# A change to a kernel

A Trainium2 kernel in raw Bass. Each change is traced through the code before it is run; then its result is given, and at the end why.

## The kernel

This version passes the check below. Parts that the changes do not touch are left out, as marked.

~~~python
from contextlib import ExitStack
import concourse.bass as bass
from concourse import mybir
F32 = mybir.dt.float32
F32R = mybir.dt.float32r
BF16 = mybir.dt.bfloat16
ALU = mybir.AluOpType
ACT = mybir.ActivationFunctionType
AX = mybir.AxisListType.X
P = 128
D = 128
B = 4
T = 1024
TILES = T // P
NT = B * TILES
BANK = 512
MASKED = -1.0e30
LN_EPS = 1e-5
class Core:
    def __init__(self, nc, ctx):
        self.nc, self.ctx = nc, ctx
        self.x = ctx.enter_context(nc.sbuf_tensor("x_resident", [P, NT, D], F32))
        self.ident = ctx.enter_context(nc.sbuf_tensor("ident", [P, P], F32))
        self.ident_bf = ctx.enter_context(nc.sbuf_tensor("ident_bf", [P, P], BF16))
        self.minus_half = ctx.enter_context(nc.sbuf_tensor("minus_half", [P, 2 * TILES], F32))
        self.one = ctx.enter_context(nc.sbuf_tensor("one", [P, 1], F32))
        self.bank = ctx.enter_context(nc.psum_tensor("banks", [P, 8, BANK], F32))
        self.keep = ctx.enter_context(nc.sbuf_tensor("keep", [P, 4], F32))
        self.x_in = [nc.alloc_semaphore(name=f"x_in{b}") for b in range(B)]
        self.passed = nc.alloc_semaphore(name="passed")
        self.stage = ""
    def sem(self, name):
        return self.nc.alloc_semaphore(name=f"{self.stage}_{name}")
    def sbuf(self, stage_ctx, name, shape, dtype=F32):
        return stage_ctx.enter_context(self.nc.sbuf_tensor(f"{self.stage}_{name}", shape, dtype))
# ... lines 36 to 48 left out
    core.stage = "load"
# ... lines 50 to 71 left out
    STEPS = 2 * TILES
    def __init__(self, core, ctx, name="ln"):
        self.core = core
        self.stats = core.sbuf(ctx, f"{name}_stats", [P, TILES, 6])
        self.moments = core.sbuf(ctx, f"{name}_moments", [P, TILES, 2])
        self.rstd = core.sbuf(ctx, f"{name}_rstd", [P, TILES])
        self.padded = core.sbuf(ctx, f"{name}_padded", [P, TILES])
        self.steps = core.sem(f"{name}_steps")
        self.padded_ready = core.sem(f"{name}_padded_ready")
        self.scaled = core.sem(f"{name}_scaled")
    def moments_of(self, dve, it):
        before = it * self.STEPS
# ... lines 84 to 94 left out
    nc, x, bank = core.nc, core.x, core.bank
    core.stage = "causal"
    scale = float(D) ** -0.5
    s_ = core.sem
    w_in, mask_made = s_("w_in"), s_("mask_made")
# ... lines 100 to 104 left out
    chunks = T // BANK
# ... lines 106 to 108 left out
        sb = lambda name, shape, dtype=F32: core.sbuf(ctx, name, shape, dtype)
# ... lines 110 to 115 left out
        top, shift, total, inverse = (sb("top", [P, TILES]), sb("shift", [P, TILES]), sb("total", [P, TILES]),
                                      sb("inverse", [P, TILES]))
# ... lines 118 to 277 left out
class Heads:
    GROUP = 4
    SLOTS = 3
    def __init__(self, core, ctx, name, heads, kind):
        nc = core.nc
        self.core, self.name, self.heads, self.kind = core, name, heads, kind
# ... lines 284 to 288 left out
        self.rows = sum(self.pairs) * self.width
        self.span = min(n for n in (32, 64, 128) if n >= self.rows + 2)
        self.per_tile = min(2, P // self.span)
        self.slabs = self.GROUP // self.per_tile
# ... lines 293 to 295 left out
        self.q_parts = nc.dram_tensor(f"{name}_q_parts", shape, dram_kind, kind="Internal").ap()
        self.k_parts = nc.dram_tensor(f"{name}_k_parts", shape, dram_kind, kind="Internal").ap()
        core.stage = name
# ... lines 299 to 301 left out
        self.k_stack = core.sbuf(ctx, "k_stack", [P, self.SLOTS, self.slabs, T], kind)
# ... lines 303 to 314 left out
        for part in range(self.parts):
            dst = dram[b * self.groups:(b + 1) * self.groups, :, :, part].rearrange("g s h e t -> (g s h) e t")
            sp.dma_start(dst, self.plain(self.cuts[n][:, b % 2, part, :])).then_inc(self.parts_out[b % 2], 16)
    def load(self, sp, n):
        b, k = n // self.groups, n % self.SLOTS
        sp.wait_ge(self.parts_out[b % 2], (b // 2 + 1) * 32 * self.parts)
        for h in range(self.per_tile):
            at = h * self.span
            for a, count in enumerate(self.pairs):
                end = at + count * self.width
                src = self.k_parts[n, :, h, 0:count].rearrange("s c e t -> (c e) s t")
                sp.dma_start(self.plain(self.k_stack[at:end, k]), src).then_inc(self.qk_in[k], 16)
                src = self.q_parts[n, :, h, a].rearrange("s e t -> e s t")
                for c in range(count):
                    rows = slice(at + c * self.width, at + (c + 1) * self.width)
                    sp.dma_start(self.plain(self.q_stack[rows, k]), src).then_inc(self.qk_in[k], 16)
                at = end
# ... lines 332 to 335 left out
def project_stage(core, hd, w, masked):
    nc, x, bank = core.nc, core.x, core.bank
    core.stage = hd.name + "_p"
    s_ = core.sem
    w_in, counted, factored, both_made, grow_made = (
        s_("w_in"), s_("counted"), s_("factored"), s_("both_made"), s_("grow_made"))
    normed, grown, biased, pads_set, ones_set = (
        s_("normed"), s_("grown"), s_("biased"), s_("pads_set"), s_("ones_set"))
# ... lines 344 to 346 left out
    kept, widened = s_("kept"), s_("widened")
    chunks = T // BANK
# ... lines 349 to 353 left out
    with ExitStack() as ctx:
        sb = lambda name, shape, dtype=F32: core.sbuf(ctx, name, shape, dtype)
# ... lines 356 to 370 left out
        with nc.Block() as block:
# ... lines 372 to 502 left out
            def _(act):
                def ones(dst, shape):
                    source = core.ident[:, 0:1].unsqueeze(2).broadcast_to([P] + shape)
                    return act.activation(dst, source, ACT.Identity, bias=core.one[:], scale=0.0)
                def copy_turned(b):
                    for c in range(chunks):
                        act.wait_ge(turned, b * chunks + (c + 1))
                        wait_past(act, projected, (b - 1) * 6)
                        dst = h_t[:, b % 2, cols(c)]
                        if masked:
                            act.activation(dst, bank[:, c, :], ACT.Identity, bias=norm_b[:],
                                           scale=norm_w[:]).then_inc(ht_copied, 1)
                        else:
                            act.activation(dst, bank[:, c, :], ACT.Copy).then_inc(ht_copied, 1)
                def grow_rows(b):
                    act.wait_ge(widened, (b + 1) * OTHERS)
                    act.wait_ge(normed, (b + 1) * TILES)
                    for i in range(TILES):
                        row = x[:, b * TILES + i, :]
                        act.activation(row, row, ACT.Identity, bias=fall[:, b, i:i + 1],
                                       scale=grow[:, b, i:i + 1]).then_inc(grown, 1)
                def cut_high(b, n):
                    wait_past(act, parts_out[b % 2], b // 2 * 32 * hd.parts)
                    for c in range(chunks):
                        act.wait_ge(projected, b * 6 + (2 * n + c + 1))
                        dst, src = parts[n][:, b % 2, 0, cols(c)], bank[:, 2 + 2 * n + c, :]
                        if masked:
                            act.activation(dst, src, ACT.Identity, bias=(q_bias, k_bias)[n][:]).then_inc(high_cut, 1)
                        else:
                            act.activation(dst, src, ACT.Copy).then_inc(high_cut, 1)
                def cut_second(b, n):
                    act.wait_ge(rest_cut, 4 * b + 2 * n + 2)
                    act.activation(parts[n][:, b % 2, 1, :], rest[:, n, :], ACT.Copy).then_inc(second_cut, 1)
                def fill_pads(b):
                    pads = hd.values[:, b * hd.groups:(b + 1) * hd.groups].rearrange(
                        "p g i (j r) -> p (g i j) r", r=32)[:, :, hd.width:32]
                    ones(pads, [hd.groups * TILES * hd.GROUP, 32 - hd.width]).then_inc(pads_set, 1)
                def keep_rows(weight):
# ... lines 541 to 546 stand in the diff
                        keep_rows(weight)
                copy_turned(0)
                if masked:
                    keep_rows(wv)
# ... lines 551 to 559 stand in the diff
                    if b + 1 < B:
# ... lines 561 to 602 left out
def attend_stage(core, hd):
    nc, bank = core.nc, core.bank
    core.stage = hd.name + "_a"
    s_ = core.sem
    G, W, T2 = hd.GROUP, hd.width, T // 2
    scale = float(D) ** -0.5
    LOADS, SLOTS, qk_in = hd.LOADS, hd.SLOTS, hd.qk_in
    q_stack, k_stack = hd.q_stack, hd.k_stack
# ... lines 611 to 615 left out
    RING, ITEMS, PAIRS = 3, 32, 16
# ... lines 617 to 628 left out
        sb = lambda name, shape, dtype=F32: core.sbuf(ctx, name, shape, dtype)
        halves = sb("halves", [P, 2, 4, G])
        top = sb("top", [P, 4, G])
        shift = sb("shift", [P, 4, 2, G], BF16)
# ... lines 633 to 828 left out
    nc, x, bank = core.nc, core.x, core.bank
    core.stage = hd.name + "_o"
    s_ = core.sem
# ... lines 832 to 880 left out
        hd = Heads(core, ctx, name, heads, kind)
# ... lines 882 to 884 left out
class Front:
    def __init__(self, core, ctx, second_eps=None, spare=0):
        self.core, self.second_eps = core, second_eps
        self.ln = LayerNorm(core, ctx)
        self.h = core.sbuf(ctx, "h", [P, TILES, D + spare])
        self.h_t = core.sbuf(ctx, "h_t", [P, T])
        self.normed, self.turned, self.copied = core.sem("normed"), core.sem("turned"), core.sem("ht_copied")
        if second_eps is not None:
            self.second, self.both = core.sbuf(ctx, "second", [P, TILES]), core.sbuf(ctx, "both", [P, TILES])
            self.small = core.sem("small")
# ... lines 895 to 909 left out
    def on_gpsimd(self, pool, it):
        ln = self.ln
        if self.second_eps is None:
            ln.rstd_of(pool, it)
            return
        wait_apart(self.core, pool, ln.steps, (it + 1) * ln.STEPS)
        pool.tensor_scalar(self.second[:], ln.moments[:, :, 1], 1.0 + self.second_eps, LN_EPS * self.second_eps,
                           ALU.mult, ALU.add).then_inc(self.small, 1)
        pool.wait_ge(self.small, it * 2 + 1)
        pool.wait_ge(self.normed, it * TILES)
        pool.tensor_tensor(self.both[:], self.second[:], self.core.minus_half[:, 0:TILES],
                           ALU.pow).then_inc(self.small, 1)
# ... lines 922 to 929 left out
    def on_scalar(self, act, it):
        for c in range(2):
# ... lines 932 to 938 stand in the diff
    H, DH, F, HT = 16, 64, 32, 4
    small_in, bias_in, weight_in = s_("small_in"), s_("bias_in"), [s_(f"{n}_in") for n in "qkvo"]
    filled, own_made, picks_made, spreads_made = s_("filled"), s_("own_made"), s_("picks_made"), s_("spreads_made")
    widened, folded, fold_copied = s_("widened"), s_("folded"), s_("fold_copied")
# ... lines 943 to 951 left out
    SPREAD, OUT = (4, 5, 0, 7), (7, 0)
    STATS = 2 * TILES
    with ExitStack() as ctx:
        sb = lambda name, shape, dtype=F32: core.sbuf(ctx, name, shape, dtype)
# ... lines 956 to 966 left out
        ones, tiny, own = sb("ones", [P, 1]), sb("tiny", [P, 1]), sb("own", [P, 4])
# ... lines 968 to 975 left out
        with nc.Block() as block:
            @block.sync
            def _(sp):
                sp.wait_ge(filled, 2)
                for tile, source in ((feat_q, w["fq"]), (feat_k, w["fk"])):
                    for k in range(2):
                        sp.dma_start(tile[k * DH:(k + 1) * DH, k * F:(k + 1) * F], source).then_inc(small_in, 16)
                sp.dma_start(wq[:], w["q"].rearrange("(t p) d -> p t d", p=P)).then_inc(weight_in[0], 16)
                sp.dma_start(wk[:], w["k"].rearrange("(t p) d -> p t d", p=P)).then_inc(weight_in[1], 16)
                for tile, source in ((bq, w["bq"]), (bk, w["bk"]), (bv, w["bv"])):
                    sp.dma_start(tile[:], source).then_inc(bias_in, 16)
# ... lines 987 to 992 stand in the diff
                pool.memset(feat_k[:], 0.0).then_inc(filled, 1)
# ... lines 994 to 1000 left out
                for b in range(B):
                    pool.wait_ge(counted, (b + 1) * STATS)
                    pool.tensor_scalar(padded[:, b], moments[:, b, :, 1], LN_EPS, None, ALU.add).then_inc(factored, 1)
# ... lines 1004 to 1017 left out
            def _(dve):
# ... lines 1019 to 1050 left out
                def add_out(b):
                    dve.wait_ge(biased_x, (b + 1) * TILES)
                    for c in range(2):
                        dve.wait_ge(projected, b * 2 + (c + 1))
                        rows = x[:, b * TILES + 4 * c:b * TILES + 4 * c + 4, :].rearrange("p i d -> p (i d)")
# ... lines 1056 to 1154 left out
            def _(pe):
# ... lines 1156 to 1215 left out
                for b in range(B):
# ... lines 1217 to 1275 left out
                    for c in range(2):
                        for i in range(4):
                            for t in range(HT):
                                mm = pe.matmul(bank[:, OUT[c], i * D:(i + 1) * D],
                                               q_f[:, b % 2, t, (4 * c + i) * P:(4 * c + i + 1) * P], head[:, t, :],
                                               start=(t == 0), stop=(t == HT - 1))
# ... lines 1282 to 1302 stand in the diff
    TOTAL, ROUND = CHUNKS * STEPS, 2 * STEPS
    TURN_AT = 10
# ... lines 1305 to 1320 stand in the diff
        hidden, active, high_cut, cut, met = s_("hidden"), s_("active"), s_("high_cut"), s_("cut"), s_("met")
# ... lines 1322 to 1365 stand in the diff
                    sp.wait_ge(added, c + 1)
                    dst = out_dram[c // 2, c % 2 * BANK:(c % 2 + 1) * BANK].rearrange("(i p) d -> p i d", p=P)
                    sp.dma_start(dst, x[:, c * 4:(c + 1) * 4, :]).then_inc(stored, 16)
                for c in range(CHUNKS):
                    if c % 2 == 0:
                        store_gates(c // 2)
                    for e in range(E):
# ... lines 1373 to 1379 stand in the diff
                    sp.wait_ge(stored, 16 * CHUNKS)
            @block.gpsimd
            def _(pool):
                front.on_gpsimd(pool, 0)
                pool.memset(earlier[:], 1.0).then_inc(mask_made, 1)
                pool.wait_ge(mask_made, 1)
# ... lines 1386 to 1396 stand in the diff
                def step(b, n, instruction):
                    instruction.then_inc(steps, 1)
# ... lines 1399 to 1401 left out
                def route(b, t):
                    if t == 2:
                        wait_past(dve, front.normed, b * TILES)
                        front.ln.moments_of(dve, b)
                    elif t == 12:
                        front.normalise(dve, b)
                    elif t in (25, 29):
                        c = (t - 25) // 4
# ... lines 1410 to 1421 stand in the diff
                        dve.wait_ge(routed, b + 1)
                        logits = bank[:, ROUTE, 0:TILES * E].rearrange("p (i e) -> p i e", e=E)
                        step(b, 1, dve.tensor_tensor(logit[:], logits,
                                                     bias[:].unsqueeze(1).broadcast_to([P, TILES, E]), ALU.add))
# ... lines 1426 to 1428 left out
                    elif t == 35:
                        after(b, 2)
                        step(b, 3, dve.tensor_tensor(logit[:], logit[:],
                                                     row_max[:].unsqueeze(2).broadcast_to([P, TILES, E]), ALU.subtract))
# ... lines 1433 to 1460 left out
                    elif t == 48:
                        after(b, 11)
                        wait_past(dve, gates_turned, b)
                        dve.tensor_tensor(gates[:].rearrange("p e i -> p i e"), chosen[:],
                                          row_inv[:].unsqueeze(2).broadcast_to([P, TILES, E]),
                                          ALU.mult).then_inc(gates_made, 1)
                def cut_hidden(n):
                    slot = n % RING
                    dve.wait_ge(high_cut, n + 1)
                    wait_past(dve, met, n - RING + 1)
                    dve.tensor_tensor(h_parts[1][:, slot, :], h[:, slot, :], h_parts[0][:, slot, :].bitcast(F32),
                                      ALU.subtract).then_inc(cut, 1)
                def gated_part(q):
                    c, e = q // E, q % E
                    dve.wait_ge(met, HC * (q + 1))
                    dve.wait_ge(gate_in[e % GATES], c * 32 + 16 * (e // GATES + 1))
                    if e == 0:
                        wait_past(dve, turned, c - 1)
# ... lines 1479 to 1485 stand in the diff
                    if e == 0:
                        return
                    dve.wait_ge(gated, q + 1)
                    wait_past(dve, summed, q - 1 - c)
                    dve.tensor_tensor(total[:, c % 2, :], total[:, c % 2, :], part[:], ALU.add).then_inc(summed, 1)
                def add_chunk(c):
# ... lines 1492 to 1527 stand in the diff
                    gated_part(q)
                    add_part(q)
                add_chunk(CHUNKS - 1)
            @block.scalar
            def _(act):
                def route(b, t):
                    if t in (20, 24):
                        c = (t - 20) // 4
                        act.wait_ge(front.turned, 2 * b + c + 1)
                        if c == 0:
                            wait_past(act, kept, b * 4)
                            wait_past(act, routed, b)
                        act.activation(front.h_t[:, c * BANK:(c + 1) * BANK], bank[:, ROUTE, :],
                                       ACT.Copy).then_inc(front.copied, 1)
                    elif t == 38:
                        act.wait_ge(steps, b * 11 + 3)
                        act.activation(e_[:], logit[:], ACT.Exp).then_inc(exped, 1)
                    elif t == 54:
# ... lines 1546 to 1583 stand in the diff
            @block.tensor
            def _(pe):
                def route(b, t):
                    if t in (18, 22):
                        c = (t - 18) // 4
                        pe.wait_ge(front.normed, b * TILES + 4 * (c + 1))
                        if c == 0:
                            wait_past(pe, gates_copied, b)
                        else:
                            pe.wait_ge(front.copied, 2 * b + 1)
                        for i in range(4):
                            last = pe.transpose(bank[:, ROUTE, i * P:(i + 1) * P], front.h[:, 4 * c + i, 0:D],
                                                core.ident[:])
                        last.then_inc(front.turned, 1)
                    elif t == 28:
                        pe.wait_ge(front.copied, 2 * b + 2)
                        for i in range(TILES):
                            last = pe.matmul(bank[:, ROUTE, i * E:(i + 1) * E], front.h_t[:, i * P:(i + 1) * P],
                                             wr_scaled[:], start=True, stop=True)
                        last.then_inc(routed, 1)
                    elif t == 52:
                        pe.wait_ge(gates_made, b + 1)
# ... lines 1606 to 1616 stand in the diff
                    e, part_of = s // HC, s % HC
# ... lines 1618 to 1620 left out
                    if c == 0 and s % (PER * HC) == 0:
# ... lines 1622 to 1629 stand in the diff
                    s, q = n % STEPS, n // HC
                    if n < STEPS and s % (PER * HC) == 0:
                        pe.wait_ge(w2_rest_cut, s // (PER * HC) + 1)
                    pe.wait_ge(cut, n + 1)
# ... lines 1634 to 1674 stand in the diff
    H, DH, RANK, PAIRS, UNITS = 16, 8, 16, 8, 16
    NORM, GATE_SCALE, Q_SCALE = 1e-5, 1.0 / 16.0, float(DH) ** -0.5
    w_in, filled, made, folded, fold_copied = s_("w_in"), s_("filled"), s_("made"), s_("folded"), s_("fold_copied")
# ... lines 1678 to 1686 left out
    DECAY, VALUE, KEY, QUERY, GATHERED, TAIL = 0, 1, 2, 4, 6, 7
    ORDER = (3, 0, 1, 2)
    y_turned, y_copied, out_done, added = s_("y_turned"), s_("y_copied"), s_("out_done"), s_("added")
    with ExitStack() as ctx:
        sb = lambda name, shape, dtype=F32: core.sbuf(ctx, name, shape, dtype)
        front = Front(core, ctx)
# ... lines 1693 to 1700 left out
        high = [sb(f"{n}_high", [P, T], F32R) for n in ("q", "k", "v", "decay")]
        low = [sb(f"{n}_low", [P, T], F32R) for n in ("q", "k", "v", "decay")]
        silu = sb("silu", [P, TILES, D])
        decay_p, v_p, kv = sb("decay_p", [P, 2, BANK]), sb("v_p", [P, 2, BANK]), sb("kv", [P, 2, BANK])
        state = sb("state", [P, 2, PAIRS, BANK])
        q_state = sb("q_state", [P, 2, BANK])
        o_t, square, y, y_t = sb("o_t", [P, BANK]), sb("square", [P, BANK]), sb("y", [P, BANK]), sb("y_t", [P, BANK])
        mean, root, step = sb("mean", [P, 4 * H]), sb("root", [P, 4 * H]), sb("step", [P, 4 * H])
        with nc.Block() as block:
            @block.sync
            def _(sp):
                for tile, source in ((wq, "q"), (wk, "k"), (wv, "v"), (wg, "g"), (wo, "o"), (g1, "g1"), (g2, "g2"),
# ... lines 1713 to 1718 stand in the diff
                with pool.Fori(0, B) as it:
                    front.on_gpsimd(pool, it)
            @block.vector
            def _(dve):
                ident = core.ident
                front.on_vector(dve, 0)
                dve.wait_ge(w_in, 144)
                dve.wait_ge(filled, 1)
                dve.tensor_scalar(wo_normed[:], wo[:], norm[:], None, ALU.mult).then_inc(made, 1)
                dve.tensor_copy(pick_d[:].rearrange("p (m v) -> p m v", v=DH),
                                ident[:].unsqueeze(2).broadcast_to([P, P, DH])).then_inc(made, 1)
# ... lines 1730 to 1739 left out
                def tail(it, c, part):
                    n = it * 2 + c
                    rows = bank[:, TAIL, :].rearrange("p (g v) -> p g v", v=DH)
# ... lines 1743 to 1962 left out
def program(nc, a, out):
    with ExitStack() as ctx:
        core = Core(nc, ctx)
# ... lines 1966 to 1970 left out
        linear = {"q": a["L1_attn_a_Wq_t"], "k": a["L1_attn_a_Wk_t"], "v": a["L1_attn_a_Wv_t"],
# ... lines 1972 to 1974 left out
        mixture = {"router_w": a["L1_ffn_router_w_t"], "router_scale": a["L1_ffn_router_ln_scale"],
                   "router_shift": a["L1_ffn_router_ln_bias"], "router_b": a["L1_ffn_router_b"],
                   "scale": a["L1_ffn_expert_ln_scale_t"], "shift": a["L1_ffn_expert_ln_bias_t"],
                   "w1": a["L1_ffn_w1_t"], "b1": a["L1_ffn_b1_t"], "w2": a["L1_ffn_w2_t"], "b2": a["L1_ffn_b2_t"]}
# ... lines 1979 to 1993 stand in the diff
            with nc.cleanup_on_exit():
# ... lines 1995 to 2048 left out
    for name, source, swapped in _LAYOUT:
# ... lines 2050 to 2064 left out
~~~

## The check

Each version is built for the chip and then run in the instruction-level simulator with its race detector on. The run must end, and the outputs must be finite and agree with the reference within bounds. A version can fail by a data race, a semaphore race, a deadlock, NaN or inf, wrong values, a read of memory that it has not written, or a refusal by the build. The simulator fills memory that was never written with NaN and refuses most reads of bytes that still belong to an earlier tile. The race detector takes semaphore waits and drains, with what follows from them, as order. Queue order serves between TensorE's matmuls and transposes, except in the row-tile case below; on another engine it does not order a compute instruction's write after an earlier compute instruction's read, whatever the distance. It also counts as data races, when nothing orders them, two engines on one PSUM bank and 32-partition quadrant, reads included; two matmuls from different row tiles of one tiling mode into one bank and quadrant; and two Pool instructions in which different Q7 cores both read or both write the same 16 partitions, the cores being counted from each operand's start partition. A wait on an engine's compute instruction covers its earlier compute instructions. Most reads of SBUF or PSUM bytes last written under another tensor's name are refused, padding included.

## Change 1, to the kernel above

~~~diff
--- before.py
+++ after.py
@@ -541,6 +541,8 @@
                     for e in range(1, 4):
                         act.activation(weight[:, e, :], weight[:, 0, :], ACT.Copy,
                                        scale=core.keep[:, e:e + 1]).then_inc(kept, 1)
+                for k in range(hd.SLOTS):
+                    ones(hd.k_stack[:, k], [hd.slabs, T]).then_inc(ones_set, 1)
                 act.wait_ge(w_in, 16 * NW)
                 if masked:
                     for weight in (wq, wk):
@@ -551,9 +553,6 @@
                 for b in range(B):
                     for n in range(2):
                         cut_high(b, n)
-                    if b == 0:
-                        for k in range(hd.SLOTS):
-                            ones(hd.k_stack[:, k], [hd.slabs, T]).then_inc(ones_set, 1)
                     if b == 1 and masked:
                         act.wait_ge(hd.wo_in, 16)
                         keep_rows(hd.wo)
@@ -932,7 +931,7 @@
             act.wait_ge(self.turned, it * 2 + (c + 1))
             act.activation(self.h_t[:, c * BANK:(c + 1) * BANK], self.core.bank[:, c, :],
                            ACT.Copy).then_inc(self.copied, 1)
-def kernel_attention_stage(core, w):
+def kernel_attention_stage(core, w, ahead):
     nc, x, bank = core.nc, core.x, core.bank
     core.stage = "lin"
     s_ = core.sem
@@ -987,6 +986,7 @@
                 sp.dma_start(out_bias[:], w["out_bias"].partition_broadcast(P)).then_inc(bias_in, 16)
                 sp.dma_start(wv[:], w["v"].rearrange("(t p) d -> p t d", p=P)).then_inc(weight_in[2], 16)
                 sp.dma_start(wo[:], w["o"].rearrange("(t p) d -> p t d", p=P)).then_inc(weight_in[3], 16)
+                ahead.load(sp)
             @block.gpsimd
             def _(pool):
                 pool.memset(feat_q[:], 0.0).then_inc(filled, 1)
@@ -1282,21 +1282,37 @@
                         mm.then_inc(projected, 1)
 EXPERTS, HIDDEN, HC = 8, 512, 4
 ROUTER_EPS = 1e-6
-class Mixture:
+class MixtureWeights:
     GROUPS, PER = 4, EXPERTS // 4
-    def __init__(self, core, ctx, name):
-        nc = core.nc
-        self.core, self.name = core, name
-        core.stage = name
+    def __init__(self, core, ctx, name, w):
+        core.stage = self.name = name
+        self.w = w
         sb = lambda n, shape, dtype=F32: core.sbuf(ctx, n, shape, dtype)
-        self.w1 = [sb(f"w1_{part}", [P, EXPERTS, HIDDEN], F32R) for part in ("high", "low")]
-        self.w2 = [sb(f"w2_{part}", [P, EXPERTS * HC, D], F32R) for part in ("high", "low")]
-        self.raw_w1 = sb("raw_w1", [P, EXPERTS, HIDDEN])
-        self.b1, self.raw_b1 = sb("b1_folded", [P, EXPERTS * HC]), sb("raw_b1", [P, EXPERTS * HC])
-        self.scale, self.shift, self.b2 = sb("scale", [P, EXPERTS]), sb("shift", [P, EXPERTS]), sb("b2", [P, EXPERTS])
-        self.x_parts = [sb(f"x_{part}", [P, T], F32R) for part in ("high0", "low0", "high1", "low1")]
-        self.gates_t = nc.dram_tensor(f"{name}_gates_t", [EXPERTS, B * T], F32, kind="Internal").ap()
-def mixture_layer(core, name, w, out_dram=None):
+        self.w1, self.w2 = sb("raw_w1", [P, EXPERTS, HIDDEN]), sb("raw_w2", [P, EXPERTS * HC, D])
+        self.b1, self.b2 = sb("raw_b1", [P, EXPERTS * HC]), sb("b2", [P, EXPERTS])
+        self.scale, self.shift = sb("scale", [P, EXPERTS]), sb("shift", [P, EXPERTS])
+        self.router_w, self.router_b = sb("router_w", [P, EXPERTS]), sb("router_b", [P, EXPERTS])
+        self.router_scale, self.router_shift = sb("router_scale", [P, 1]), sb("router_shift", [P, 1])
+        self.router_in, self.small_in = core.sem("router_in"), core.sem("small_in")
+        self.w1_in = [core.sem(f"w1_in{g}") for g in range(self.GROUPS)]
+        self.w2_in = [core.sem(f"w2_in{g}") for g in range(self.GROUPS)]
+    def rows(self, g):
+        return slice(g * self.PER, (g + 1) * self.PER), slice(g * self.PER * HC, (g + 1) * self.PER * HC)
+    def load(self, sp):
+        w = self.w
+        for tile, name in ((self.router_w, "router_w"), (self.router_scale, "router_scale"),
+                           (self.router_shift, "router_shift")):
+            sp.dma_start(tile[:], w[name]).then_inc(self.router_in, 16)
+        sp.dma_start(self.router_b[:], w["router_b"].partition_broadcast(P)).then_inc(self.router_in, 16)
+        for tile, name in ((self.scale, "scale"), (self.shift, "shift"), (self.b1, "b1"), (self.b2, "b2")):
+            sp.dma_start(tile[:], w[name]).then_inc(self.small_in, 16)
+        for g in range(self.GROUPS):
+            experts, chunks = self.rows(g)
+            sp.dma_start(self.w1[:, experts, :], w["w1"][experts].rearrange("e d n -> d e n")).then_inc(
+                self.w1_in[g], 16)
+            sp.dma_start(self.w2[:, chunks, :],
+                         w["w2"][experts].rearrange("e (c p) d -> p (e c) d", p=P)).then_inc(self.w2_in[g], 16)
+def mixture_layer(core, name, raw, out_dram=None):
     nc, x, bank = core.nc, core.x, core.bank
     E = EXPERTS
     CHUNKS, STEPS, LAG, RING, GATES = B * T // BANK, EXPERTS * HC, 5, 8, 4
@@ -1305,16 +1321,19 @@
     HID, OUT, TURN, ROUTE = 0, 4, 6, 7
     PRODUCTS = ((0, 0), (0, 1), (1, 0))
     with ExitStack() as ctx:
-        mx = Mixture(core, ctx, name)
-        GROUPS, PER = mx.GROUPS, mx.PER
-        core.stage = mx.name + "_r"
+        GROUPS, PER = raw.GROUPS, raw.PER
+        core.stage = name
+        w1 = [core.sbuf(ctx, f"w1_{part}", [P, E, HIDDEN], F32R) for part in ("high", "low")]
+        w2 = [core.sbuf(ctx, f"w2_{part}", [P, E * HC, D], F32R) for part in ("high", "low")]
+        b1 = core.sbuf(ctx, "b1_folded", [P, E * HC])
+        x_parts = [core.sbuf(ctx, f"x_{part}", [P, T], F32R) for part in ("high0", "low0", "high1", "low1")]
+        gates_dram = nc.dram_tensor(f"{name}_gates_t", [E, B * T], F32, kind="Internal").ap()
+        core.stage = name + "_r"
         s_ = core.sem
-        w_in, small_in, mask_made, prep, prep_mm, widened = (
-            s_("w_in"), s_("small_in"), s_("mask_made"), s_("prep"), s_("prep_mm"), s_("widened"))
+        mask_made, prep, prep_mm, widened = s_("mask_made"), s_("prep"), s_("prep_mm"), s_("widened")
         routed, steps, exped, gates_turned, gates_copied, gates_out, kept, gates_made = (
             s_("routed"), s_("steps"), s_("exped"), s_("gates_turned"), s_("gates_copied"), s_("gates_out"), s_("kept"),
             s_("gates_made"))
-        w1_in, w2_in = [s_(f"w1_in{g}") for g in range(GROUPS)], [s_(f"w2_in{g}") for g in range(GROUPS)]
         folded, b1_done, w1_scaled, w1_cut, w2_cut, w2_rest_cut = (
             s_("folded"), s_("b1_done"), s_("w1_scaled"), s_("w1_cut"), s_("w2_cut"), s_("w2_rest_cut"))
         gate_in = [s_(f"gate_in{k}") for k in range(GATES)]
@@ -1322,44 +1341,27 @@
         gated, summed, turned, added = s_("gated"), s_("summed"), s_("turned"), s_("added")
         stored = s_("stored")
         sb = lambda name, shape, dtype=F32: core.sbuf(ctx, name, shape, dtype)
-        core.stage = mx.name + "_f"
+        core.stage = name + "_f"
         front = Front(core, ctx, second_eps=ROUTER_EPS)
-        core.stage = mx.name + "_r"
-        wr, wr_scaled, scale, shift = sb("wr", [P, E]), sb("wr_scaled", [P, E]), sb("scale", [P, 1]), sb("shift", [P, 1])
-        shift_wide = sb("shift_wide", [P, P])
-        router_b, bias = sb("router_b", [P, E]), sb("bias", [P, E])
+        core.stage = name + "_r"
+        wr_scaled, shift_wide, bias = sb("wr_scaled", [P, E]), sb("shift_wide", [P, P]), sb("bias", [P, E])
         earlier = sb("earlier", [P, E, E])
         logit, e_ = sb("logit", [P, TILES, E]), sb("e", [P, TILES, E])
         row_max, row_sum, row_inv = sb("row_max", [P, TILES]), sb("row_sum", [P, TILES]), sb("row_inv", [P, TILES])
         above, equal = sb("above", [P, TILES, E, E]), sb("equal", [P, TILES, E, E])
         rank, chosen = sb("rank", [P, TILES, E]), sb("chosen", [P, TILES, E])
         gates, gates_rows = sb("gates", [P, E, TILES]), sb("gates_rows", [E * TILES, P])
-        core.stage = mx.name + "_e"
-        raw_w2 = sb("raw_w2", [P, E * HC, D])
+        core.stage = name + "_e"
         gate = sb("gate", [P, GATES, BANK])
         h = sb("h", [P, RING, BANK])
         h_parts = [sb("h_high", [P, RING, BANK], F32R), sb("h_low", [P, RING, BANK], F32R)]
         part, total = sb("part", [P, BANK]), sb("total", [P, 2, BANK])
-        def of_expert_group(ap, g, rows):
-            return ap[:, g * rows:(g + 1) * rows, :]
         with nc.Block() as block:
             @block.sync
             def _(sp):
-                for tile, source in ((wr, w["router_w"]), (scale, w["router_scale"]), (shift, w["router_shift"])):
-                    sp.dma_start(tile[:], source).then_inc(w_in, 16)
-                sp.dma_start(router_b[:], w["router_b"].partition_broadcast(P)).then_inc(w_in, 16)
-                for tile, source in ((mx.scale, w["scale"]), (mx.shift, w["shift"]), (mx.raw_b1, w["b1"]),
-                                     (mx.b2, w["b2"])):
-                    sp.dma_start(tile[:], source).then_inc(small_in, 16)
-                for g in range(GROUPS):
-                    sp.dma_start(of_expert_group(mx.raw_w1, g, PER),
-                                 w["w1"][g * PER:(g + 1) * PER].rearrange("e d n -> d e n")).then_inc(w1_in[g], 16)
-                    sp.dma_start(of_expert_group(raw_w2, g, PER * HC),
-                                 w["w2"][g * PER:(g + 1) * PER].rearrange("e (c p) d -> p (e c) d", p=P)).then_inc(
-                                     w2_in[g], 16)
                 def store_gates(b):
                     sp.wait_ge(gates_copied, b + 1)
-                    dst = mx.gates_t[:, b * T:(b + 1) * T].rearrange("e (i p) -> e i p", p=P)
+                    dst = gates_dram[:, b * T:(b + 1) * T].rearrange("e (i p) -> e i p", p=P)
                     sp.dma_start(dst, gates_rows[:]).then_inc(gates_out, 16)
                     sp.wait_ge(gates_out, 16 * (b + 1))
                 def store_chunk(c):
@@ -1373,7 +1375,7 @@
                         if out_dram is not None and c and e == 6:
                             store_chunk(c - 1)
                         wait_past(sp, gated, c * E + (e - GATES + 1))
-                        src = mx.gates_t[e:e + 1, c * BANK:(c + 1) * BANK].broadcast_to([P, BANK])
+                        src = gates_dram[e:e + 1, c * BANK:(c + 1) * BANK].broadcast_to([P, BANK])
                         sp.dma_start(gate[:, e % GATES, :], src).then_inc(gate_in[e % GATES], 16)
                 if out_dram is not None:
                     store_chunk(CHUNKS - 1)
@@ -1386,11 +1388,13 @@
                 pool.affine_select(out=earlier[:], in_=earlier[:], compare_op=ALU.is_gt, fill=0.0, base=0,
                                    pattern=[[1, E], [-1, E]], channel_multiplier=0).then_inc(mask_made, 1)
                 for g in range(GROUPS):
+                    if g == 2:
+                        front.on_gpsimd(pool, 1)
                     pool.wait_ge(w2_cut, g + 1)
-                    pool.tensor_tensor(of_expert_group(mx.w2[1], g, PER * HC), of_expert_group(raw_w2, g, PER * HC),
-                                       of_expert_group(mx.w2[0], g, PER * HC).bitcast(F32),
+                    rows = raw.rows(g)[1]
+                    pool.tensor_tensor(w2[1][:, rows, :], raw.w2[:, rows, :], w2[0][:, rows, :].bitcast(F32),
                                        ALU.subtract).then_inc(w2_rest_cut, 1)
-                for b in range(1, B):
+                for b in range(2, B):
                     front.on_gpsimd(pool, b)
             @block.vector
             def _(dve):
@@ -1410,12 +1414,12 @@
                         dve.wait_ge(front.copied, 2 * b + c + 1)
                         if c == 0:
                             wait_past(dve, hidden, (b - 1) * ROUND)
-                        high = mx.x_parts[b % 2 * 2][:, c * BANK:(c + 1) * BANK]
+                        high = x_parts[b % 2 * 2][:, c * BANK:(c + 1) * BANK]
                         dve.tensor_copy(high, front.h_t[:, c * BANK:(c + 1) * BANK]).then_inc(kept, 1)
                     elif t in (26, 30):
                         c = (t - 26) // 4
                         dve.wait_ge(kept, b * 4 + 2 * c + 1)
-                        high, low = (mx.x_parts[b % 2 * 2 + k][:, c * BANK:(c + 1) * BANK] for k in range(2))
+                        high, low = (x_parts[b % 2 * 2 + k][:, c * BANK:(c + 1) * BANK] for k in range(2))
                         dve.tensor_tensor(low, front.h_t[:, c * BANK:(c + 1) * BANK], high.bitcast(F32),
                                           ALU.subtract).then_inc(kept, 1)
                     elif t == 33:
@@ -1479,7 +1483,7 @@
                     else:
                         wait_past(dve, summed, q - 1 - c)
                     dst = total[:, c % 2, :] if e == 0 else part[:]
-                    dve.scalar_tensor_tensor(dst, bank[:, OUT + q % 2, :], mx.b2[:, e:e + 1], gate[:, e % GATES, :],
+                    dve.scalar_tensor_tensor(dst, bank[:, OUT + q % 2, :], raw.b2[:, e:e + 1], gate[:, e % GATES, :],
                                              ALU.add, ALU.mult).then_inc(gated, 1)
                 def add_part(q):
                     c, e = q // E, q % E
@@ -1492,36 +1496,55 @@
                     dve.wait_ge(turned, c + 1)
                     rows = x[:, c * 4:(c + 1) * 4, :].rearrange("p i d -> p (i d)")
                     dve.tensor_tensor(rows, rows, bank[:, TURN, :], ALU.add).then_inc(added, 1)
+                def cut_w1(g, part):
+                    rows = raw.rows(g)[0]
+                    high, low = (tile[:, rows, :] for tile in w1)
+                    if part == 0:
+                        dve.wait_ge(w1_scaled, PER * (g + 1))
+                        dve.tensor_copy(high, raw.w1[:, rows, :]).then_inc(w1_cut, 1)
+                    else:
+                        dve.wait_ge(w1_cut, 2 * g + 1)
+                        dve.tensor_tensor(low, raw.w1[:, rows, :], high.bitcast(F32), ALU.subtract).then_inc(w1_cut, 1)
+                def fold_b1(g):
+                    rows = raw.rows(g)[1]
+                    dve.wait_ge(folded, g + 1)
+                    dve.tensor_tensor(b1[:, rows], bank[:, TURN, rows], raw.b1[:, rows], ALU.add).then_inc(b1_done, 1)
                 route(0, 2)
-                dve.wait_ge(w_in, 64)
+                dve.wait_ge(raw.router_in, 64)
                 dve.wait_ge(mask_made, 2)
-                dve.tensor_scalar(wr_scaled[:], wr[:], scale[:], None, ALU.mult).then_inc(widened, 1)
-                dve.tensor_copy(shift_wide[:], shift[:].broadcast_to([P, P])).then_inc(widened, 1)
+                dve.tensor_scalar(wr_scaled[:], raw.router_w[:], raw.router_scale[:], None, ALU.mult).then_inc(widened, 1)
+                dve.tensor_copy(shift_wide[:], raw.router_shift[:].broadcast_to([P, P])).then_inc(widened, 1)
                 route(0, 12)
+                dve.wait_ge(raw.small_in, 64)
+                fold_b1(0)
+                cut_w1(0, 0)
+                cut_w1(0, 1)
                 dve.wait_ge(prep_mm, 1)
-                dve.tensor_tensor(bias[:], bank[:, ROUTE, 0:E], router_b[:], ALU.add).then_inc(prep, 1)
+                dve.tensor_tensor(bias[:], bank[:, ROUTE, 0:E], raw.router_b[:], ALU.add).then_inc(prep, 1)
+                for t in (25, 26, 29, 30):
+                    route(0, t)
                 dve.wait_ge(prep, 1)
-                for t in range(13, 49):
+                for t in (33, 34, 35):
                     route(0, t)
-                for g in range(GROUPS):
-                    high, low = (of_expert_group(tile, g, PER) for tile in mx.w1)
-                    dve.wait_ge(w1_scaled, PER * (g + 1))
-                    dve.tensor_copy(high, of_expert_group(mx.raw_w1, g, PER)).then_inc(w1_cut, 1)
-                    dve.wait_ge(w1_cut, 2 * g + 1)
-                    dve.tensor_tensor(low, of_expert_group(mx.raw_w1, g, PER), high.bitcast(F32),
-                                      ALU.subtract).then_inc(w1_cut, 1)
-                    if g == 0:
-                        dve.wait_ge(folded, GROUPS)
-                        dve.tensor_tensor(mx.b1[:], bank[:, TURN, 0:E * HC], mx.raw_b1[:], ALU.add).then_inc(b1_done, 1)
+                gated_at = {max(8 + HC * q, (11, 13)[min(q, 1)]): q for q in range(TOTAL // HC - 2)}
                 for n in range(TOTAL):
                     cut_hidden(n)
-                    q, s = (n - 8) // HC, n % STEPS
-                    if n >= 8 and n % HC == 0:
-                        gated_part(q)
-                    if n >= 8 and n % HC == 1:
-                        add_part(q)
+                    s = n % STEPS
+                    if n in gated_at:
+                        gated_part(gated_at[n])
+                    if n - 1 in gated_at:
+                        add_part(gated_at[n - 1])
                     if n >= STEPS and s == TURN_AT + 2:
                         add_chunk(n // STEPS - 1)
+                    if n < 6:
+                        for t in ((40, 41), (42,), (43, 44), (45, 46), (47,), (48,))[n]:
+                            route(0, t)
+                    g, at = n // (PER * HC) + 1, n % (PER * HC)
+                    if g < GROUPS:
+                        if at == 3:
+                            fold_b1(g)
+                        if at in (4, 5):
+                            cut_w1(g, at - 4)
                     if n // ROUND + 1 < B:
                         route(n // ROUND + 1, n % ROUND)
                 for q in range(TOTAL // HC - 2, TOTAL // HC):
@@ -1546,38 +1569,41 @@
                         act.wait_ge(gates_turned, b + 1)
                         wait_past(act, gates_out, b * 16)
                         act.activation(gates_rows[:], bank[0:E * TILES, ROUTE, 0:P], ACT.Copy).then_inc(gates_copied, 1)
-                def scale_w1(g):
+                def scale_w1(g, e):
                     act.wait_ge(folded, g + 1)
-                    for e in range(g * PER, (g + 1) * PER):
-                        act.activation(mx.raw_w1[:, e, :], mx.raw_w1[:, e, :], ACT.Copy,
-                                       scale=mx.scale[:, e:e + 1]).then_inc(w1_scaled, 1)
+                    act.activation(raw.w1[:, g * PER + e, :], raw.w1[:, g * PER + e, :], ACT.Copy,
+                                   scale=raw.scale[:, g * PER + e:g * PER + e + 1]).then_inc(w1_scaled, 1)
                 def cut_w2(g):
-                    act.wait_ge(w2_in[g], 16)
-                    act.activation(of_expert_group(mx.w2[0], g, PER * HC), of_expert_group(raw_w2, g, PER * HC),
-                                   ACT.Copy).then_inc(w2_cut, 1)
+                    rows = raw.rows(g)[1]
+                    act.wait_ge(raw.w2_in[g], 16)
+                    act.activation(w2[0][:, rows, :], raw.w2[:, rows, :], ACT.Copy).then_inc(w2_cut, 1)
                 def cut_high(n):
                     act.wait_ge(active, n + 1)
                     wait_past(act, met, n - RING + 1)
                     act.activation(h_parts[0][:, n % RING, :], h[:, n % RING, :], ACT.Copy).then_inc(high_cut, 1)
+                for e in range(PER):
+                    scale_w1(0, e)
                 for t in range(0, 25):
                     route(0, t)
-                scale_w1(0)
+                cut_w2(0)
                 route(0, 38)
-                cut_w2(0)
-                scale_w1(1)
-                route(0, 54)
-                cut_w2(1)
-                for g in range(2, GROUPS):
-                    scale_w1(g)
-                    cut_w2(g)
-                act.wait_ge(b1_done, 1)
                 for n in range(TOTAL):
                     act.wait_ge(hidden, n + 1)
+                    if n < STEPS and n % (PER * HC) == 0:
+                        act.wait_ge(b1_done, n // (PER * HC) + 1)
                     wait_past(act, cut, n - RING + 1)
                     act.activation(h[:, n % RING, :], bank[:, HID + n % 4, :], ACT.Gelu,
-                                   bias=mx.b1[:, n % STEPS:n % STEPS + 1]).then_inc(active, 1)
+                                   bias=b1[:, n % STEPS:n % STEPS + 1]).then_inc(active, 1)
                     if n:
                         cut_high(n - 1)
+                    if n == 10:
+                        route(0, 54)
+                    g, at = n // (PER * HC) + 1, n % (PER * HC)
+                    if g < GROUPS:
+                        if at in (1, 3):
+                            scale_w1(g, at // 2)
+                        if at == 5:
+                            cut_w2(g)
                     if n // ROUND + 1 < B:
                         route(n // ROUND + 1, n % ROUND)
                 cut_high(TOTAL - 1)
@@ -1606,11 +1632,11 @@
                         pe.transpose(bank[0:E * TILES, ROUTE, 0:P], gates[:].rearrange("p e i -> p (e i)"),
                                      core.ident[:]).then_inc(gates_turned, 1)
                 def fold_shift(g):
-                    pe.wait_ge(w1_in[g], 16)
+                    pe.wait_ge(raw.w1_in[g], 16)
                     for e in range(g * PER, (g + 1) * PER):
                         for c in range(HC):
-                            last = pe.matmul(bank[:, TURN, e * HC + c:e * HC + c + 1], mx.raw_w1[:, e, c * P:(c + 1) * P],
-                                             mx.shift[:, e:e + 1], start=True, stop=True)
+                            last = pe.matmul(bank[:, TURN, e * HC + c:e * HC + c + 1], raw.w1[:, e, c * P:(c + 1) * P],
+                                             raw.shift[:, e:e + 1], start=True, stop=True)
                     last.then_inc(folded, 1)
                 def to_hidden(n):
                     c, s = n // STEPS, n % STEPS
@@ -1622,8 +1648,8 @@
                         pe.wait_ge(w1_cut, 2 * (s // (PER * HC)) + 2)
                     wait_past(pe, active, n - 3)
                     for k, (a, half) in enumerate(PRODUCTS):
-                        last = pe.matmul(bank[:, HID + n % 4, :], mx.w1[a][:, e, part_of * P:(part_of + 1) * P],
-                                         mx.x_parts[b % 2 * 2 + half][:, c % 2 * BANK:(c % 2 + 1) * BANK],
+                        last = pe.matmul(bank[:, HID + n % 4, :], w1[a][:, e, part_of * P:(part_of + 1) * P],
+                                         x_parts[b % 2 * 2 + half][:, c % 2 * BANK:(c % 2 + 1) * BANK],
                                          start=(k == 0), stop=(k == 2))
                     last.then_inc(hidden, 1)
                 def to_output(n):
@@ -1634,41 +1660,41 @@
                     if n % HC == 0:
                         wait_past(pe, gated, q - 1)
                     for k, (a, half) in enumerate(PRODUCTS):
-                        last = pe.matmul(bank[:, OUT + q % 2, :], mx.w2[a][:, s, :], h_parts[half][:, n % RING, :],
+                        last = pe.matmul(bank[:, OUT + q % 2, :], w2[a][:, s, :], h_parts[half][:, n % RING, :],
                                          start=(n % HC == 0 and k == 0), stop=(n % HC == HC - 1 and k == 2))
                     last.then_inc(met, 1)
                 def turn_chunk(c):
                     pe.wait_ge(summed, (c + 1) * (E - 1))
                     wait_past(pe, added, c)
                     if c == 0:
-                        pe.wait_ge(b1_done, 1)
+                        pe.wait_ge(b1_done, GROUPS)
                     for i in range(4):
                         last = pe.transpose(bank[:, TURN, i * P:(i + 1) * P], total[:, c % 2, i * P:(i + 1) * P],
                                             core.ident[:])
                     last.then_inc(turned, 1)
+                pe.wait_ge(raw.small_in, 64)
+                fold_shift(0)
                 pe.wait_ge(widened, 2)
-                pe.matmul(bank[:, ROUTE, 0:E], shift_wide[:], wr[:], start=True, stop=True).then_inc(prep_mm, 1)
-                pe.wait_ge(small_in, 64)
-                fold_shift(0)
+                pe.matmul(bank[:, ROUTE, 0:E], shift_wide[:], raw.router_w[:], start=True, stop=True).then_inc(prep_mm, 1)
                 pe.wait_ge(prep, 1)
                 for t in range(0, 29):
                     route(0, t)
-                fold_shift(1)
-                route(0, 52)
-                for g in range(2, GROUPS):
-                    fold_shift(g)
                 for n in range(TOTAL):
                     to_hidden(n)
                     if n >= LAG:
                         to_output(n - LAG)
                     if n >= STEPS and n % STEPS == TURN_AT:
                         turn_chunk(n // STEPS - 1)
+                    if n == 9:
+                        route(0, 52)
+                    if n < STEPS and n % (PER * HC) == 0 and n // (PER * HC) + 1 < GROUPS:
+                        fold_shift(n // (PER * HC) + 1)
                     if n // ROUND + 1 < B:
                         route(n // ROUND + 1, n % ROUND)
                 for n in range(TOTAL - LAG, TOTAL):
                     to_output(n)
                 turn_chunk(CHUNKS - 1)
-def recurrent_stage(core, w):
+def recurrent_stage(core, w, ahead):
     nc, x, bank = core.nc, core.x, core.bank
     core.stage = "rec"
     s_ = core.sem
@@ -1713,6 +1739,7 @@
                                      (g_bias, "g_bias")):
                     sp.dma_start(tile[:], w[source]).then_inc(w_in, 16)
                 sp.dma_start(norm[:], w["norm"].rearrange("(o v) -> o v", o=1).broadcast_to([H, DH])).then_inc(w_in, 16)
+                ahead.load(sp)
             @block.gpsimd
             def _(pool):
                 pool.memset(gather[:], 0.0).then_inc(filled, 1)
@@ -1979,15 +2006,18 @@
         recurrent = {"q": a["L1_attn_b_Wq"], "k": a["L1_attn_b_Wk"], "v": a["L1_attn_b_Wv"], "g": a["L1_attn_b_Wg"],
                      "o": a["L1_attn_b_Wo"], "g1": a["L1_attn_b_Wg1_t"], "g2": a["L1_attn_b_Wg2"],
                      "g_bias": a["L1_attn_b_bg2"], "norm": a["L1_attn_b_g_norm_w"]}
+        def with_experts(name, stage, w, out_dram=None):
+            with ExitStack() as ctx:
+                raw = MixtureWeights(core, ctx, name, mixture)
+                stage(core, w, raw)
+                mixture_layer(core, name, raw, out_dram)
         plan = [
             lambda: causal_stage(core, a["L0_attn_a_x"], a["L0_attn_a_Wq_t"], a["L0_attn_a_Wk_t"], a["L0_attn_a_Wv_t"]),
             lambda: heads_layer(core, "nested1", 8, nested, True, F32R),
             lambda: heads_layer(core, "wide", 16, wide, False, BF16),
             lambda: heads_layer(core, "nested2", 8, nested, True, F32R),
-            lambda: kernel_attention_stage(core, linear),
-            lambda: mixture_layer(core, "mix1", mixture),
-            lambda: recurrent_stage(core, recurrent),
-            lambda: mixture_layer(core, "mix2", mixture, out),
+            lambda: with_experts("mix1", kernel_attention_stage, linear),
+            lambda: with_experts("mix2", recurrent_stage, recurrent, out),
         ]
         load_stage(core, a["L0_attn_a_x"])
         for layer in plan:
~~~

### Trace

1. Hunks in order.
- project_stage ACT: `ones(hd.k_stack[:, k], ...)` with `ones_set` moves from after the first `cut_high` pair to before `act.wait_ge(w_in, 16 * NW)`.
- kernel_attention_stage and recurrent_stage take `ahead`; SP ends with `ahead.load(sp)`.
- `MixtureWeights` owns raw w1/w2/b1/b2/scale/shift/router tensors and `router_in`, `small_in`, `w1_in[4]`, `w2_in[4]`.
- mixture_layer allocates w1, w2, b1, x_parts and gates_dram itself; its weight loads leave its SP block.
- Pool: `front.on_gpsimd(pool, 1)` goes between groups 1 and 2.
- DVE: `fold_b1(g)` and `cut_w1(g, part)` per group (TURN bank 6, `b1_done`, `w1_cut`); router steps 40 to 48 move into n=0..5; `gated_at` replaces the n%4 test.
- ACT: `scale_w1(g, e)`, `cut_w2(g)`, `route(0, 54)` go into the loop; `b1_done` is waited per group.
- PE: `fold_shift(0)` first, others at n=0, 8, 16; `route(0, 52)` at n=9; `turn_chunk(0)` waits `b1_done` 4.
- program: `with_experts` wraps stage and mixture.

2. Moved ones. The source is `core.ident[:, 0:1]`, with `scale=0.0` and `bias=core.one[:]`, both from before this stage and already usable by `fill_pads`. Could the DMA in `Heads.load` meet the fill? The load waits `parts_out`, which follows the cuts; previously the fill stood after the first `cut_high` pair, and `ones_set` ordered it. That wait's line is left out; the increment count stays SLOTS, and an earlier fill cannot weaken it. The three removed lines contained no wait.

3. Loads in flight across the stage end. The raw tensors are entered in the outer ExitStack, so their bytes outlive the stage. Readers: DVE waits `raw.router_in` 64 (four DMAs) before router_w, router_scale, router_shift and router_b. It waits `raw.small_in` 64 (four DMAs) before b1 and b2. PE waits `small_in` 64 and `w1_in[g]` 16; its router_w read follows `widened` 2. ACT reads raw.scale and raw.w1 after `folded`, which lies behind PE's waits. `cut_w2` waits `w2_in[g]`; Pool follows `w2_cut`. Every wait asks for the full count, which is what the Trainium skill's page on DMA requires.

4. Names and space. Sems and tensors with stage "mix1" (`raw_w1`, `router_w`, `w1_high`, `x_high0`) do not repeat. In the mixture, the large tensors come to: x 16384, w1+w2+raw+h_parts 131072, x_parts 16384, gate 8192, h 16384, part+total 6144, front h+h_t 8192, above+equal 4096, in all 206848 bytes. The small ones add roughly 4 KiB, against about 212800 usable. That is close, but the old list has the same tensors at the same sizes: raw_w1, raw_w2, wr, scale, shift, router_b. The total is unchanged. The recurrent stage's printed buffers are about 100 KiB, plus x and 33 KiB raw. The linear stage grows by about 33 KiB; its sizes are left out.

5. TURN bank. Does PE `fold_shift(1)` write bank 6 while DVE `fold_b1(0)` reads it? PE runs it at n=0 after `to_hidden(0)`, which waits `w1_cut` 2. DVE issues `fold_b1(0)` before `cut_w1(0, 0)` and `(0, 1)`, so that wait covers the read. For group 2, PE n=8 waits `w1_cut` 4; DVE does fold_b1(1) at n=3, cuts at 4 and 5. Group 3: PE n=16 waits 6, from DVE n=13, with fold_b1(2) at 11. The last read, at n=19, is before `turn_chunk(0)` at n=42 through `b1_done` 4. A `start=True` matmul clears bits only, so unread columns keep data.

6. raw.w1 in place. `scale_w1(g, e)` waits `folded` g+1, so PE's read is done. ACT at n=1 and 3 gives `w1_scaled` 4; DVE n=4 waits `PER * 2` = 4. n=9, 11 give 6 for DVE n=12; n=17, 19 give 8 for n=20. `at // 2` is 0, then 1.

7. x_parts. Formerly `w1_cut` came after all `kept` increments; now cut_w1(0) precedes routes 25 to 30. Is `to_hidden(0)` still ordered behind x_parts? The three lines ahead of the `w1_cut` test are left out; they also set `b`. `w1_cut` never orders batches 1 to 3, and whether a wait on `kept` there covers b=0 cannot be read. No fault is shown.

8. Before the loop. PE fold_shift(0) gives `folded` 1; ACT scales; DVE folds, cuts, waits `prep_mm`. PE issues prep_mm after `widened`, which DVE gave before `route(0, 12)`. PE waits `prep` 1 before overwriting ROUTE with transposes. DVE 25/26/29/30 raise `kept` 1 to 4 in order, and bias is read at 33 behind `prep`. ACT `route(0, 38)` waits `steps` 3, set at 35. Steps 4 to 11 are eight, and 40..47 are eight numbers; lines 1433 to 1460 are left out, but the count fits.

9. Loop deadlock, n=0..13. DVE n=5 makes gates; it needs high_cut 6 from ACT n=6 and hidden 7. PE n=8 needs `w1_cut` 4 (DVE n=5). PE n=9 turns gates (needs `gates_made`, DVE n=5). ACT n=8 needs `b1_done` 2 (DVE n=3); ACT n=10 copies gates and SP stores and reloads. DVE n=11 `gated_part(0)` needs met 4 (PE n=8) and gate_in. PE n=13 `to_output(8)` waits `gated` 1 from DVE n=11, which needs high_cut 12, ACT n=12, hidden 13, PE n=12. No cycle.

10. Pool. w2_cut 1 is before ACT's loop, w2_cut 2 at ACT n=5; then `on_gpsimd(pool, 1)` needs moments from DVE n=2 and normed 8. DVE n=12 normalises with it. w2_cut 3 comes at ACT n=13, and PE n=21 needs `w2_rest_cut` 3. w2_cut 4 at ACT n=21 serves PE n=29.

11. Later trips. PE n=16 waits w1_cut 6 (DVE n=13, needing hidden 15). PE n=24 waits 8 (DVE n=21, needing hidden 23); PE n=21 waits gated 3 (DVE n=16). ACT n=16 and 24 wait `b1_done` 3 and 4 (DVE n=11, 19). ROUTE: PE n=18 waits `gates_copied` 1, from ACT n=10.

12. `gated_at`: keys 11, 13, 16, 20, ..., 252 for q=0..61; the tail handles 62 and 63, 64 in all. add_part follows at 12, 14, 17. gated_part(2) waits `summed` 1, given at 14. add_part(7) at n=37 precedes turn_chunk(0) at 42.

13. Weighing. No printed line shows a fault. The riskiest new access is fold_shift(g+1) in bank 6 against DVE's fold_b1(g) read, closed by PE's `w1_cut` wait behind that read. The residue is linear-stage space and the hidden `kept` wait. The forecast is a pass.

Verdict before the run: it passes the check (chance of passing: 80 in 100).

### Result

The version passed the check. It also gave the right result on a Trainium2 chip.

## Why change 1 passed

A near version deadlocked:

~~~text
DeadlockException: Deadlock detected!
simulate(): machine quiescent with 6 timeline(s) still parked — deadlock:
  Core 0: PE waits for DVE, DVE waits for PL, PL waits for ACT, ACT waits for PE.
  The program has branches, so an instruction said to be still to come may never run.
  Core 0: PE is stuck at I-29554 (EventSemaphore, just before kernel.py:1649): mix1_r_w1_cut (Sem172) is 5 and must be >= 6. DVE I-26478 (TensorTensor, kernel.py:1505) would add 1, but comes 13 instructions after I-26462, where DVE is stuck; 2 more instructions would add to it.
[cut]
~~~

From that version to this one:

~~~diff
--- before.py
+++ after.py
@@ -1389,9 +1389,11 @@
                                    pattern=[[1, E], [-1, E]], channel_multiplier=0).then_inc(mask_made, 1)
                 for g in range(GROUPS):
+                    if g == 2:
+                        front.on_gpsimd(pool, 1)
                     pool.wait_ge(w2_cut, g + 1)
                     rows = raw.rows(g)[1]
                     pool.tensor_tensor(w2[1][:, rows, :], raw.w2[:, rows, :], w2[0][:, rows, :].bitcast(F32),
                                        ALU.subtract).then_inc(w2_rest_cut, 1)
-                for b in range(1, B):
+                for b in range(2, B):
                     front.on_gpsimd(pool, b)
             @block.vector
~~~

The riskiest place is the Pool order. In the mixture loop, DVE runs `route(1, 12)` at n=12, which calls `front.normalise(dve, 1)` and needs the reciprocal roots that Pool makes in `front.on_gpsimd(pool, 1)`. ACT now issues `cut_w2(g)` inside its own loop: `w2_cut` 2 comes at n=5, 3 at n=13, 4 at n=21.

In the near version Pool served batch 1 only after all four groups. The message shows the ring: PE waits for DVE, DVE for Pool, Pool for ACT, ACT for PE. `mix1_r_w1_cut` is 5, the count after `cut_w1(2, 0)` at DVE n=12. PE at n=16 needs 6, which `cut_w1(2, 1)` gives at n=13. The message does not name the Pool wait; it is likely `w2_cut` 4, since ACT n=21 needs `hidden` 22 and PE has given only 16.

`if g == 2: front.on_gpsimd(pool, 1)` cuts the ring. Pool then needs only `w2_cut` 2 (ACT n=5, `hidden` 6), the moments of DVE n=2 and `normed` 8, all earlier than DVE n=12. The rule comes from the code: queued work must not stand behind a wait whose increment depends on that work. The message confirms it.

The trace in hindsight. The forecast was right. Step 10 decided it: it places `on_gpsimd(pool, 1)` after `w2_cut` 2 at ACT n=5 and before DVE n=12 "normalises with it". Step 13 named another access as riskiest, `fold_shift` in bank 6, which step 5 had closed by the `w1_cut` wait.

Steps 2, 4, 7 and 8 left points to unprinted lines: the `ones_set` wait, the linear stage's sizes, the `kept` wait ahead of `to_hidden`, and the router steps between 35 and 48. The pass settles the space and the build, and shows no race or deadlock at the others in the simulator; the chip run gave the right result.

To carry over. When preparation work is moved into a pipelined loop, trace each in-order queue that serves two consumers. Check that the item needed first does not stand behind a wait whose increment comes from a later trip of the same loop.
